# A change to a kernel

A Trainium2 kernel in Tile for eight cores. Each change is traced through the code before it is run; then its result is given, and at the end why.

## The inputs

From the reference program:

~~~python
kernel_name = 'mk_conv_attn_hybrid_d2_conv_nhwc96_b0d37e'
~~~

The reference program's inputs, by name, type and shape, before any split over the cores:

~~~text
x: bfloat16 [4, 64, 64, 96]
L0_conv_ln_gamma: bfloat16 [96]
L0_conv_ln_beta: bfloat16 [96]
L0_conv_W_in: bfloat16 [96, 4896]
L0_conv_b_in: bfloat16 [4896]
L0_conv_W_out: bfloat16 [96, 96]
L0_conv_b_out: bfloat16 [96]
L1_attn_Wqkv: bfloat16 [96, 288]
L1_attn_bqkv: bfloat16 [288]
L1_attn_Wff: bfloat16 [96, 96]
L1_attn_bff: bfloat16 [96]
L1_ffn_W1: bfloat16 [384, 96]
L1_ffn_b1: bfloat16 [384]
L1_ffn_W2: bfloat16 [96, 384]
L1_ffn_b2: bfloat16 [96]
~~~

## The kernel

This version passes the check below.

~~~python
import numpy as np
import ml_dtypes
import concourse.bass as bass
from concourse import mybir
from concourse.libnrt import get_dma_mask_from_physical, logical_to_physical_core_id
from concourse.libnrt import PhysicalAddress
BF = mybir.dt.bfloat16
F32 = mybir.dt.float32
F16 = mybir.dt.float16
U16 = mybir.dt.uint16
AL = mybir.AluOpType
AF = mybir.ActivationFunctionType
ET = mybir.EngineType
LNEXP = "natural_log_exp_and_others"
NU = 24
PLAN = ((0, 2, 0, 0, 128), (2, 4, 1, 0, 128), (4, 6, 2, 0, 128), (6, 7, 3, 0, 64), (7, 8, 3, 64, 64))
ONE_BF2 = float(np.array([1, 1], ml_dtypes.bfloat16).view(np.float32)[0])
ONE_HF2 = float(np.array([1, 1], np.float16).view(np.float32)[0])
C = 96
H = 48
T = 4096
CH = 512
NCH = T // CH
NG = 4
GRP = 512
MAGIC = float(3 * 2 ** 30)
def input_shard_spec():
    return {"x": (("core_a", "core_b"), None, None, None)}
def _tables():
    bf = np.zeros((128, 128 + 144 + 96 + 96 + 64 + 96 + 64 * 12), np.float32)
    off = {}
    pos = 0
    def put(name, arr):
        nonlocal pos
        off[name] = (pos, arr.shape[0], arr.shape[1])
        bf[: arr.shape[0], pos:pos + arr.shape[1]] = arr
        pos += arr.shape[1]
    put("ident", np.eye(128, dtype=np.float32))
    ind = np.zeros((128, 144), np.float32)
    for cg in range(3):
        for p in range(128):
            ind[p, cg * 48 + cg * 16 + p // 8] = 1.0
    put("ind", ind)
    j = -1.0 / 96.0
    jhi = float(np.float32(j).astype(ml_dtypes.bfloat16))
    put("jhi", np.full((96, 96), jhi, np.float32))
    put("jlo", np.full((96, 96), j - jhi, np.float32))
    oh = np.zeros((96, 64), np.float32)
    for k in range(8):
        oh[:, k * 8 + k] = 1.0
    put("oh", oh)
    hm = np.zeros((96, 96), np.float32)
    for h in range(6):
        hm[h * 16:(h + 1) * 16, h * 16:(h + 1) * 16] = 16.0
    put("hm", hm)
    sel = np.zeros((8, 8 * 96), np.float32)
    for k in range(8):
        sel[k, k * 96:(k + 1) * 96] = 1.0
    put("sel", sel)
    f = np.zeros((96, 288), np.float32)
    f[:, 0:96] = np.eye(96) - 1.0 / 96.0
    for c in range(96):
        g = c // 3
        f[g * 3:(g + 1) * 3, 96 + c] = 1.0 / 3.0
    f[:, 192:288] = np.eye(96)
    return bf.astype(ml_dtypes.bfloat16), off, f
def kernel(tc, ins, outs):
    nc = tc.nc
    out = outs[0]
    x = ins["x"]
    tab, off, ftab = _tables()
    tab_d = nc.inline_tensor(tab, name="tab_bf")
    ftab_d = nc.inline_tensor(ftab, name="tab_f32")
    one_d = (nc.inline_tensor(np.ones((1, T), ml_dtypes.bfloat16), name="one_bf"),
             nc.inline_tensor(np.ones((1, T), np.float16), name="one_hf"))
    W_in, b_in = ins["L0_conv_W_in"], ins["L0_conv_b_in"]
    with (
        tc.sbuf_pool(name="const", bufs=1) as cp,
        tc.sbuf_pool(name="work", bufs=2) as wp,
    ):
        yo = cp.tile([H, NG * GRP], BF, name="yo")
        s1o = cp.tile([C, C], BF, name="s1o")
        gath = cp.tile([128, 8, NG, 384], BF, name="gath")
        with tc.collective(
            replica_groups=[list(range(8))],
            shared_outs=[yo[:], s1o[:], gath[:]],
            sems=6 + NG,
        ) as cc, tc.manual_schedule():
            body(nc, tc, cc, ins, out, x, tab, off, tab_d, ftab_d, one_d, W_in, b_in,
                 cp, wp, yo, s1o, gath)
def peer(arm, rank):
    logical = arm.logical - arm.logical % 8 + rank
    phys = logical_to_physical_core_id(logical, arm.node_id_4)
    pa = PhysicalAddress.from_phys(phys, node_id=arm.node_id_4)
    return pa, get_dma_mask_from_physical(arm.pa.phys, phys)
def body(nc, tc, cc, ins, out, x, tab, off, tab_d, ftab_d, one_d, W_in, b_in,
         cp, wp, yo, s1o, gath):
    nc.scalar.preload_act_table_set(LNEXP)
    ones = cp.tile([128, 512], BF, name="ones")
    nc.vector.memset(ones[:].bitcast(F32), ONE_BF2)
    tabs = cp.tile([128, tab.shape[1]], BF, name="tabs")
    nc.sync.dma_start(out=tabs[:, 0:128], in_=tab_d[:, 0:128])
    xt = cp.tile([128, 8, 4, C], BF, name="xt")
    xv = x.rearrange("b h w c -> (b h w) c").rearrange("(m p j) c -> p m j c", p=128, j=4)
    for i, eng in enumerate((nc.scalar, nc.sync, nc.scalar, nc.sync)):
        eng.dma_start(out=xt[:, 2 * i:2 * i + 2], in_=xv[:, 2 * i:2 * i + 2])
    nc.scalar.dma_start(out=tabs[:, 128:], in_=tab_d[:, 128:])
    ftabs = cp.tile([C, 288], F32, name="ftabs")
    nc.gpsimd.dma_start(out=ftabs[:], in_=ftab_d[:, :])
    def K(name):
        o, r, n = off[name]
        return tabs[0:r, o:o + n]
    ident = K("ident")
    i96 = ident[0:C, 0:C]
    hb_sp = nc.sync.partition_id() % 2
    hb_pe = nc.tensor.partition_id() % 2
    NW = 3 * H + 3 * 768
    W = cp.tile([128, NW], BF, name="W")
    nc.vector.memset(W[C:128, :].bitcast(F32), 0.0)
    b_in2 = b_in.rearrange("(o n) -> o n", o=1)
    big_in = W_in[:, 3 * C:].rearrange("c (k n) -> c k n", k=3)
    big_b = b_in2[:, 3 * C:].rearrange("c (k n) -> c k n", k=3)
    for base, dst in ((2 * C, 0), (0, H)):
        nc.sync.dma_start(out=W[0:C, dst:dst + H], in_=W_in[:, bass.ds(hb_sp * H + base, H)])
        nc.sync.dma_start(out=W[C:C + 1, dst:dst + H], in_=b_in2[:, bass.ds(hb_sp * H + base, H)])
    Wv = W[:, 3 * H:].rearrange("c (k n) -> c k n", k=3)
    nc.sync.dma_start(out=Wv[0:C], in_=big_in[:, :, bass.ds(hb_sp * 768, 768)])
    nc.sync.dma_start(out=Wv[C:C + 1], in_=big_b[:, :, bass.ds(hb_sp * 768, 768)])
    nc.sync.dma_start(out=W[0:C, 2 * H:3 * H], in_=W_in[:, bass.ds(hb_sp * H + C, H)])
    nc.sync.dma_start(out=W[C:C + 1, 2 * H:3 * H], in_=b_in2[:, bass.ds(hb_sp * H + C, H)])
    AO, BO, CO = 3 * H, 3 * H + 768, 3 * H + 1536
    xT = cp.tile([128, T], BF, name="xT")
    xn = cp.tile([128, T], F16, name="xn")
    nc.vector.memset(xT[C:128, :].bitcast(F32), ONE_BF2)
    ua = cp.tile([128, NG * GRP], BF, name="ua")
    gam8 = cp.tile([8, C], BF, name="gam8")
    nc.gpsimd.dma_start(out=gam8[:], in_=ins["L0_conv_ln_gamma"].rearrange("(o n) -> o n", o=1).to_broadcast([8, C]))
    betab = cp.tile([C, 1], BF, name="betab")
    nc.gpsimd.dma_start(out=betab[:], in_=ins["L0_conv_ln_beta"].rearrange("(n o) -> n o", o=1))
    w1 = cp.tile([128, 3, C], BF, name="w1")
    nc.gpsimd.dma_start(out=w1[:], in_=ins["L1_ffn_W1"].rearrange("(b p) c -> p b c", p=128))
    w2 = cp.tile([C, 384], BF, name="w2")
    nc.gpsimd.dma_start(out=w2[:], in_=ins["L1_ffn_W2"][:, :])
    b1 = cp.tile([128, 3, 1], BF, name="b1")
    nc.gpsimd.dma_start(out=b1[:], in_=ins["L1_ffn_b1"].rearrange("(b p o) -> p b o", p=128, o=1))
    b2 = cp.tile([128, C], BF, name="b2")
    nc.gpsimd.dma_start(out=b2[:], in_=ins["L1_ffn_b2"].rearrange("(o n) -> o n", o=1).to_broadcast([128, C]))
    Ib = cp.tile([128, C], BF, name="Ib")
    nc.vector.memset(Ib[C:128, :], 0.0)
    nc.gpsimd.dma_start(out=Ib[0:C, :], in_=tab_d[0:C, 0:C])
    nc.gpsimd.dma_start(out=Ib[C:C + 1, :], in_=ins["L0_conv_b_out"].rearrange("(o n) -> o n", o=1))
    Wqkv = cp.tile([128, 288], BF, name="Wqkv")
    nc.vector.memset(Wqkv[C:128, :], 0.0)
    nc.gpsimd.dma_start(out=Wqkv[0:C, :], in_=ins["L1_attn_Wqkv"][:, :])
    nc.gpsimd.dma_start(out=Wqkv[C:C + 1, :], in_=ins["L1_attn_bqkv"].rearrange("(o n) -> o n", o=1))
    Wff = cp.tile([C, C], BF, name="Wff")
    nc.gpsimd.dma_start(out=Wff[:], in_=ins["L1_attn_Wff"][:, :])
    bff = cp.tile([1, C], BF, name="bff")
    nc.gpsimd.dma_start(out=bff[:], in_=ins["L1_attn_bff"].rearrange("(o n) -> o n", o=1))
    nc.gpsimd.memset(xn[C:128, :].bitcast(F32), ONE_HF2)
    nc.gpsimd.memset(ua[C:128, :].bitcast(F32), ONE_BF2)
    Wo = cp.tile([H, 2, C], BF, name="Wo")
    nc.sync.dma_start(out=Wo[:, 0, :], in_=ins["L0_conv_W_out"][bass.ds(hb_sp * H, H), :])
    nc.sync.dma_start(out=Wo[:, 1, :], in_=ins["L0_conv_W_out"][bass.ds(H - hb_sp * H, H), :])
    eps = cp.tile([128, 2], F32, name="eps")
    nc.vector.memset(eps[:, 0:1], 1e-5)
    nc.vector.memset(eps[:, 1:2], 1e-3)
    du = cp.tile([C, T + 1], F16, name="du")
    nc.vector.memset(du[:, 0:1], 0.0)
    gd = cp.tile([H, T], F16, name="gd")
    ysb = [cp.tile([H, 2, 4 * p[4]], BF, name="ysb%d" % i) for i, p in enumerate(PLAN)]
    xo = cp.tile([128, NG * GRP], BF, name="xo")
    t_tok = cp.tile([128, NG, 4, C], F32, name="t_tok")
    u_tok = [cp.tile([PLAN[i][4], 4, C + 1], BF, name="u_tok%d" % i) for i in range(len(PLAN))]
    for u in u_tok:
        nc.gpsimd.memset(u[:, :, C:C + 1], 1.0)
    M = cp.tile([128, C], BF, name="M")
    nc.vector.memset(M[C:128, :], 0.0)
    W1T = cp.tile([C, 3, 128], F16, name="W1T")
    W2T = cp.tile([128, 3, C], F16, name="W2T")
    b1f = cp.tile([128, 3], F32, name="b1f")
    b2h = cp.tile([128, C], F16, name="b2h")
    WqT = cp.tile([C, C + 1], BF, name="WqT")
    s1 = cp.tile([C, C], BF, name="s1")
    n1 = cp.tile([C, C], BF, name="n1")
    e97 = cp.tile([1, C + 1], BF, name="e97")
    nc.vector.memset(e97[:], 0.0)
    nc.vector.memset(e97[:, C:C + 1], 1.0)
    def q_mul(ap16):
        u = ap16.bitcast(U16)
        nc.vector.tensor_scalar(u, u, MAGIC, MAGIC, AL.add, AL.subtract)
    def moments(src, n, name):
        bs = wp.tile([n, 4, 6], F32, name=name + "b")
        mv = wp.tile([n, 4, 2], F32, name=name + "m")
        for q in range(4):
            nc.vector.bn_stats(bs[:, q, :], src[:, q, :])
        for q in range(4):
            nc.vector.bn_aggr(mv[:, q, :], bs[:, q, :])
        return mv
    def rstd(mv, n, name):
        lv = wp.tile([n, 4], F32, name=name + "l")
        nc.scalar.activation(lv[:], mv[:, :, 1], AF.Ln, bias=eps[0:n, 0:1])
        r = wp.tile([n, 4], F32, name=name + "r")
        nc.scalar.activation(r[:], lv[:], AF.Exp, scale=-0.5)
        return r
    def center(dst, src, mv, r):
        for q in range(4):
            nc.vector.tensor_scalar(dst[:, q, :], src[:, q, :], mv[:, q, 0:1], r[:, q:q + 1], AL.subtract, AL.mult)
    idh = cp.tile([128, 128], F16, name="idh")
    nc.gpsimd.tensor_copy(idh[:], ident)
    Gs = cp.tile([C + 1, C + 1], F16, name="Gs")
    Hs = cp.tile([C + 1, C], BF, name="Hs")
    with (
        tc.psum_pool(name="psb", bufs=2) as psb,
        tc.psum_pool(name="psm", bufs=1) as psm,
    ):
        scan_phase(**{k: v for k, v in locals().items()})
    with tc.psum_pool(name="pst", bufs=1) as pst:
        tail_phase(**{k: v for k, v in locals().items() if k not in ("psb", "psm")})
def scan_phase(nc, tc, cc, ins, cp, wp, psb, psm, yo, s1o, xt, K, ident, i96, hb_pe, W, AO, BO, CO,
               gam8, betab, Wo, Ib, Wqkv, Wff, bff, w1, w2, b1, b2, eps, ones, xT, xn, ua, du, gd, ysb, xo, t_tok, u_tok,
               M, W1T, W2T, b1f, b2h, WqT, s1, n1, e97, q_mul, moments, rstd, center, Gs, Hs, ftabs, hb_sp, **_):
    def big(shape, dt, name):
        return psb.tile(shape, dt, name=name, tag="big")
    def misc(shape, name, dt=F32):
        return psm.tile(shape, dt, name=name, tag="misc", bufs=2)
    def warm(n):
        p = misc([128, CH], "warm")
        for _ in range(n):
            nc.tensor.matmul(p[:], ones[:, 0:128], ones[:], start=True, stop=True)
    warm(7)
    bst = cp.tile([C, 8, 6], F32, name="bst")
    for m in range(8):
        tp = big([C, 4, 128], BF, "tp") if m % 2 else misc([C, 4, 128], "tp", BF)
        for j in range(4):
            nc.tensor.transpose(tp[:, j, :], xt[:, m, j, :], ident)
        nc.vector.bn_stats(bst[:, m, :], tp[:].rearrange("c j p -> c (j p)"))
        nc.scalar.copy(xT[0:C, m * CH:(m + 1) * CH].rearrange("c (p j) -> c j p", j=4), tp[:])
    nc.sync.dma_start(out=xo[:].rearrange("c (k h w) -> c k h w", h=1, w=256),
                      in_=xT[:].rearrange("c (k h w) -> c k h w", h=2, w=256)[:, :, bass.ds(hb_sp, 1), :])
    st = cp.tile([C, 8], F32, name="st")
    nc.vector.bn_aggr(st[:, 0:2], bst[:].rearrange("c a b -> c (a b)"))
    nc.vector.scalar_tensor_tensor(st[:, 1:2], st[:, 0:1], st[:, 0:1], st[:, 1:2], AL.mult, AL.add)
    warm(3)
    gs = misc([C, 2], "gs")
    nc.tensor.matmul(gs[:], ftabs[:, 96:192], st[:, 0:2], start=True, stop=True)
    nc.vector.tensor_copy(st[:, 2:4], gs[:])
    nc.vector.scalar_tensor_tensor(st[:, 4:5], st[:, 2:3], st[:, 2:3], st[:, 3:4], AL.mult, AL.subtract)
    nc.scalar.activation(st[:, 5:6], st[:, 4:5], AF.Ln, bias=eps[0:C, 0:1], scale=-1.0)
    nc.scalar.activation(st[:, 6:7], st[:, 5:6], AF.Exp, scale=-0.5)
    W1 = cp.tile([128, C], F16, name="Wcen")
    nc.vector.memset(W1[C:128, :], 0.0)
    nc.vector.scalar_tensor_tensor(st[:, 7:8], st[:, 2:3], -1.0, st[:, 6:7], AL.mult, AL.mult)
    nc.vector.tensor_scalar(W1[0:C, :], ftabs[:, 0:96], st[:, 6:7], None, AL.mult)
    warm(7)
    po = misc([1, C], "po")
    nc.tensor.matmul(po[:], st[:, 7:8], ftabs[:, 0:96], start=True, stop=True)
    nc.vector.tensor_copy(W1[C:C + 1, :], po[:])
    selg = cp.tile([8, 8, C], F16, name="selg")
    nc.gpsimd.tensor_tensor(selg[:], K("sel").rearrange("p (a b) -> p a b", a=8),
                            gam8[:, None, :].to_broadcast([8, 8, C]), AL.mult)
    betaf = cp.tile([C, 1], F32, name="betaf")
    nc.gpsimd.tensor_copy(betaf[:], betab[:])
    oh = K("oh").rearrange("p (a b) -> p a b", a=8)
    vs = psm.tile([8, CH], F32, name="vs", tag="kv", bufs=1)
    sqs = []
    def square_sum(i):
        for j in range(2):
            m = 2 * i + j
            nc.tensor.matmul(vs[:], oh[:, m, :], sqs[i][:, j, :], start=(m == 0), stop=(m == 7))
    for i in range(4):
        zp = big([C, 2, CH], F32, "zp")
        for j in range(2):
            m = 2 * i + j
            nc.tensor.matmul(zp[:, j, :], W1[:], xT[:, m * CH:(m + 1) * CH], start=True, stop=True)
        sq = wp.tile([C, 2, CH], BF, name="sq")
        nc.scalar.activation(sq[:], zp[:], AF.Square)
        nc.vector.tensor_copy(xn[0:C, 2 * i * CH:2 * (i + 1) * CH].rearrange("c (a b) -> c a b", a=2), zp[:])
        sqs.append(sq)
        if i:
            square_sum(i - 1)
    warm(2)
    square_sum(3)
    warm(5)
    lv = wp.tile([8, CH], F32, name="lv", bufs=1)
    nc.scalar.activation(lv[:], vs[:], AF.Ln, bias=eps[0:8, 1:2], scale=1.0 / 96.0)
    rf = wp.tile([8, CH], F16, name="rf", bufs=1)
    nc.scalar.activation(rf[:], lv[:], AF.Exp, scale=-0.5)
    w1h = cp.tile([128, 3, C], F16, name="w1h")
    w1b = cp.tile([128, 3, C], BF, name="w1b")
    w2h = cp.tile([C, 384], F16, name="w2h")
    w2b = cp.tile([C, 384], BF, name="w2b")
    b1h = cp.tile([128, 3], F16, name="b1h")
    for h_, o_ in ((w1h[:], w1[:]), (w2h[:], w2[:]), (b1h[:], b1[:, :, 0]), (b2h[:], b2[:])):
        nc.vector.tensor_copy(h_, o_)
    for h_ in (w1h, w2h, b1h, b2h):
        q_mul(h_[:])
    nc.vector.tensor_copy(w1b[:], w1h[:])
    nc.vector.tensor_copy(w2b[:], w2h[:])
    nc.vector.tensor_copy(b1f[:], b1h[:])
    def weights(b):
        tp = misc([C, 128], "tw1", BF)
        nc.tensor.transpose(tp[:], w1b[:, b, :], ident)
        tp2 = misc([128, C], "tw2", BF)
        nc.tensor.transpose(tp2[:], w2b[:, b * 128:(b + 1) * 128], i96)
        yield
        nc.scalar.copy(W1T[:, b, :], tp[:])
        nc.scalar.copy(W2T[:, b, :], tp2[:])
    def wq():
        tq = misc([C, C + 1], "tq", BF)
        nc.tensor.transpose(tq[:], Wqkv[0:C + 1, 0:C], ident[0:C + 1, 0:C + 1])
        yield
        nc.scalar.copy(WqT[:], tq[:])
    def scale(m):
        sl = slice(m * CH, (m + 1) * CH)
        rb = misc([C, CH], "rb")
        nc.tensor.matmul(rb[:], selg[:, m, :], rf[:], start=True, stop=True)
        yield
        nc.vector.tensor_tensor(xn[0:C, sl], xn[0:C, sl], rb[:], AL.mult)
    def shift(m):
        yield
        sl = slice(m * CH, (m + 1) * CH)
        eng = nc.vector if m < 2 else nc.gpsimd
        eng.tensor_scalar(xn[0:C, sl], xn[0:C, sl], 1.0, betaf[:], AL.mult, AL.add)
    def delta(m):
        sl = slice(m * CH, (m + 1) * CH)
        dup = misc([C, CH], "dup")
        nc.tensor.matmul(dup[:], W[:, 0:C], xn[:, sl], start=True, stop=True)
        yield
        nc.scalar.copy(du[:, m * CH + 1:(m + 1) * CH + 1], dup[:])
    def gate(m):
        sl = slice(m * CH, (m + 1) * CH)
        gp = misc([H, CH], "gp")
        nc.tensor.matmul(gp[:], W[:, C:C + H], xn[:, sl], start=True, stop=True)
        yield
        gsb[m] = wp.tile([H, CH], F16, name="gsb")
        nc.scalar.activation(gsb[m][:], gp[:], AF.Sigmoid)
    def gate_mul(m):
        yield
        sl = slice(m * CH, (m + 1) * CH)
        nc.vector.tensor_tensor(gd[:, sl], gsb[m][:], du[0:H, m * CH + 1:(m + 1) * CH + 1], AL.mult)
    rows, gsb = {}, {}
    def spread(m):
        yield
        c0 = m * CH
        dbc = wp.tile([128, 3, CH], F16, name="dbc")
        ubc = wp.tile([128, 3, CH], F16, name="ubc")
        for cg in range(3):
            nc.sync.dma_start(out=dbc[:, cg, :],
                              in_=du[cg * 16:(cg + 1) * 16, c0:c0 + CH].rearrange("(a o) t -> a o t", o=1).to_broadcast([16, 8, CH]))
            nc.sync.dma_start(out=ubc[:, cg, :],
                              in_=du[H + cg * 16:H + (cg + 1) * 16, c0 + 1:c0 + 1 + CH].rearrange("(a o) t -> a o t", o=1).to_broadcast([16, 8, CH]))
        rows[m] = dbc, ubc
    ind = K("ind").rearrange("p (a b) -> p a b", a=3)
    a_s, b_s, c_s, ap_, bp_, g_, cg_, yp_ = ({} for _ in range(8))
    groups = ((AO, "pa", a_s, 3), (BO, "pb", b_s, 3), (CO, "pc", c_s, 4))
    def proj(k, which):
        m, cg = divmod(k, 3)
        c0 = m * CH
        for base, name, dst, bufs in groups[which]:
            p = big([128, 2, CH], F32, name)
            for sh in range(2):
                o = base + cg * 256 + sh
                nc.tensor.matmul(p[:, sh, :], W[:, o:o + 255:2], xn[:, c0:c0 + CH], start=True, stop=True)
            dst[k] = wp.tile([128, 2, CH], F16, name=name + "s", bufs=bufs)
            nc.scalar.copy(dst[k][:], p[:])
    def mul_a(k):
        m, cg = divmod(k, 3)
        ap_[k] = wp.tile([128, 2, CH], F16, name="ap_")
        nc.vector.tensor_tensor(ap_[k][:], a_s.pop(k)[:], rows[m][0][:, cg:cg + 1, :].to_broadcast([128, 2, CH]), AL.mult)
    def mul_b(k):
        m, cg = divmod(k, 3)
        bp_[k] = wp.tile([128, 2, CH], F16, name="bp_", bufs=3)
        nc.gpsimd.tensor_tensor(bp_[k][:], b_s.pop(k)[:], rows[m][1][:, cg:cg + 1, :].to_broadcast([128, 2, CH]), AL.mult)
    def scan(k, sh):
        if sh == 0:
            g_[k] = wp.tile([128, 2, CH], BF, name="g%d" % (k % 3))
        init = 0.0 if k < 3 else g_[k - 3][:, sh, CH - 1:CH]
        nc.vector.tensor_tensor_scan(g_[k][:, sh, :], ap_[k][:, sh, :], bp_[k][:, sh, :], init, AL.mult, AL.add)
    def mul_c(k):
        cg_[k] = wp.tile([128, 2, CH], BF, name="cgp", bufs=3)
        eng = nc.vector if k % 3 == 0 or k >= 22 else nc.gpsimd
        eng.tensor_tensor(cg_[k][:], c_s.pop(k)[:], g_[k][:], AL.mult)
    def total(k):
        m, cg = divmod(k, 3)
        if cg == 0:
            yp_[m] = psm.tile([H, CH], F32, name="yp", tag="y", bufs=1)
        for sh in range(2):
            nc.tensor.matmul(yp_[m][:], ind[:, cg, :], cg_[k][:, sh, :],
                             start=(cg == 0 and sh == 0), stop=(cg == 2 and sh == 1))
    def finish(m):
        c0 = m * CH
        i = next(i for i, p in enumerate(PLAN) if p[0] <= m < p[1])
        o = (m - PLAN[i][0]) * 256
        nc.vector.tensor_tensor(ysb[i][:, :, o:o + 256],
                                yp_[m][:].rearrange("c (h w) -> c h w", h=2),
                                gd[:, c0:c0 + CH].rearrange("c (h w) -> c h w", h=2), AL.mult)
    def send(i):
        yield
        k0, k1 = PLAN[i][0:2]
        for arm in tc.SwitchCoreId([ET.Pool], n=128):
            r = arm.logical % 8
            pa, mask = peer(arm, r ^ 1)
            cc.remote_dma(yo[:, k0 * 256:k1 * 256], ysb[i][:, 1 - r % 2, :], remote_sem=cc.sems[i],
                          pid=pa.pnc, routing_id=pa.rid, dma_engine_mask=mask)
    def arrive(i):
        yield
        k0, k1 = PLAN[i][0:2]
        cc.wait_inc(cc.sems[i], 16, acquire=[yo[:, k0 * 256:k1 * 256]])
    gram = [None]
    parts = {}
    def post_sum(i):
        k0, k1, grp, p0, n = PLAN[i]
        tp = parts[i, "tp"] = misc([n, 4, C], "tps")
        for q in range(4):
            c0, c1 = k0 * 256 + q, k1 * 256
            nc.tensor.matmul(tp[:, q, :], xo[:, c0:c1:4], Ib[:], start=True, stop=False)
            nc.tensor.matmul(tp[:, q, :], ysb[i][:, bass.ds(hb_pe, 1), q::4], Wo[:, 0, :], start=False, stop=False)
            nc.tensor.matmul(tp[:, q, :], yo[:, c0:c1:4], Wo[:, 1, :], start=False, stop=True)
        yield
        nc.scalar.copy(t_tok[p0:p0 + n, grp], tp[:])
        parts[i, "mv"] = moments(tp, n, "pu")
    def post_rstd(i):
        yield
        parts[i, "r"] = rstd(parts[i, "mv"], PLAN[i][4], "pu")
    def post_norm(i):
        yield
        center(u_tok[i][:, :, 0:C], parts[i, "tp"], parts[i, "mv"], parts[i, "r"])
    def post_gram(i):
        k0, k1, grp, p0, n = PLAN[i]
        if gram[0] is None:
            gram[0] = psm.tile([C + 1, C + 1], F32, name="gram", tag="kv", bufs=1)
        for q in range(4):
            nc.tensor.matmul(gram[0][:], u_tok[i][:, q, :], u_tok[i][:, q, :],
                             start=(i == 0 and q == 0), stop=(i == len(PLAN) - 1 and q == 3))
        ut = misc([C, 4, n], "ut", BF)
        for q in range(4):
            nc.tensor.transpose(ut[:, q, :], u_tok[i][:, q, 0:C], ident[0:n, 0:n])
        yield
        nc.scalar.copy(ua[0:C, grp * GRP:(grp + 1) * GRP].rearrange("c (q p) -> c q p", q=4)[:, :, p0:p0 + n], ut[:])
    jobs = {}
    def at(slot, fn, *args):
        jobs.setdefault(slot, []).append((fn, args))
    def table():
        yield
        nc.scalar.preload_act_table_set(LNEXP)
    for m in range(2, 8):
        at(m - 2, scale, m)
        at(m - 1, shift, m)
        at(m, delta, m)
        at(3 * m - 3, spread, m)
    for m in range(8):
        s = m if m < 2 else 7 + m // 2
        at(s, gate, m)
        at(s + 1, gate_mul, m)
    at(12, table)
    for b in range(3):
        at(14 + b, weights, b)
    at(17, wq)
    for i, s in enumerate((9, 14, 20, 23, 25)):
        for d, fn in enumerate((send, arrive, post_sum, post_rstd, post_norm, post_gram)):
            at(s + d, fn, i)
    def run(fn, *args):
        for _ in fn(*args):
            pass
    run(scale, 0)
    run(shift, 0)
    run(delta, 0)
    run(spread, 0)
    run(scale, 1)
    run(shift, 1)
    proj(0, slice(0, 3))
    run(delta, 1)
    run(spread, 1)
    proj(1, slice(0, 3))
    mul_b(0)
    mul_a(0)
    last = max(jobs)
    NEED = {"weights": 2}
    NEED.update(dict.fromkeys(("shift", "gate_mul", "spread", "send", "arrive", "post_rstd", "post_norm", "table"), 0))
    for k in range(last + 1):
        if k + 2 < NU:
            proj(k + 2, slice(0, 1))
        if 0 <= k - 2 < NU:
            total(k - 2)
        now = []
        for fn, args in jobs.get(k, ()):
            need = NEED.get(fn.__name__, 1)
            while now and sum(n for _, n in now) + need > 2:
                next(now.pop(0)[0], None)
            job = fn(*args)
            next(job, None)
            now.append((job, need))
        if k + 2 < NU:
            proj(k + 2, slice(1, 3))
        if k < NU:
            scan(k, 0)
        if k + 1 < NU:
            mul_b(k + 1)
            mul_a(k + 1)
        if k < NU:
            scan(k, 1)
        if 0 <= k - 1 < NU:
            mul_c(k - 1)
        if 0 <= k - 2 < NU and (k - 2) % 3 == 2:
            finish((k - 2) // 3)
        for job, _ in now:
            next(job, None)
    nc.scalar.mul(Gs[:], gram[0][:], 1.0 / 64.0)
    hp = misc([C + 1, C], "hp")
    nc.tensor.matmul(hp[:], Gs[:], Wqkv[0:C + 1, C:2 * C], start=True, stop=True)
    nc.scalar.copy(Hs[:], hp[:])
    sp = misc([C, C], "sp")
    nc.tensor.matmul(sp[:], Wqkv[0:C + 1, 2 * C:3 * C], Hs[:], start=True, stop=True)
    nc.vector.tensor_tensor(s1[:], sp[:], K("hm"), AL.mult)
    for arm in tc.SwitchCoreId([ET.Pool], n=128):
        pa, mask = peer(arm, (arm.logical % 8) ^ 1)
        cc.remote_dma(s1o[:], s1[:], remote_sem=cc.sems[5], pid=pa.pnc, routing_id=pa.rid, dma_engine_mask=mask)
    cc.wait_inc(cc.sems[5], 16, acquire=[s1o[:]])
    n1p = misc([C, C], "n1p")
    nc.tensor.matmul(n1p[:], s1[:], Wff[:], start=True, stop=False)
    nc.tensor.matmul(n1p[:], s1o[:], Wff[:], start=False, stop=True)
    nc.vector.tensor_copy(n1[:], n1p[:])
    mp = misc([C + 1, C], "mp")
    nc.tensor.matmul(mp[:], WqT[:], n1[:], start=True, stop=False)
    nc.tensor.matmul(mp[:], e97[:], bff[:], start=False, stop=True)
    nc.vector.tensor_copy(M[0:C + 1, :], mp[:])
def tail_phase(nc, tc, cc, out, cp, wp, pst, gath, t_tok, ua, M, W1T, W2T, b1f, b2h, idh,
               q_mul, moments, rstd, center, **_):
    ov = out.rearrange("b h w c -> b (h w c)").rearrange("b (k h q e) -> b k h q e", k=8, h=2, q=64)
    def group(grp):
        hold = {}
        def attend():
            t2p = pst.tile([128, 4, C], F32, name="t2p", bufs=2)
            for q in range(4):
                o = grp * GRP + q * 128
                nc.tensor.matmul(t2p[:, q, :], ua[:, o:o + 128], M[:], start=True, stop=True)
            t2 = hold["t2"] = wp.tile([128, 4, C], F32, name="t2", bufs=4)
            nc.vector.tensor_tensor(t2[:], t2p[:], t_tok[:, grp], AL.add)
            hold["mv"] = moments(t2, 128, "fu")
        def normal():
            r = rstd(hold["mv"], 128, "fu")
            xk = hold["xk"] = wp.tile([128, 4, C], F16, name="xk")
            center(xk, hold["t2"], hold["mv"], r)
            q_mul(xk[:])
        def turn():
            xp = pst.tile([C, 4, 128], F16, name="xp")
            for q in range(4):
                nc.tensor.transpose(xp[:, q, :], hold["xk"][:, q, :], idh[:])
            hold["xq"] = wp.tile([C, GRP], F16, name="xq")
            nc.scalar.copy(hold["xq"][:].rearrange("c (q p) -> c q p", q=4), xp[:])
        def hidden():
            h1 = wp.tile([128, 3, GRP], F16, name="h1", bufs=1)
            h2 = hold["h2"] = wp.tile([128, 3, GRP], F16, name="h2")
            for b in range(3):
                hp = pst.tile([128, GRP], F32, name="hp", bufs=3)
                nc.tensor.matmul(hp[:], W1T[:, b, :], hold["xq"][:], start=True, stop=True)
                nc.scalar.copy(h1[:, b, :], hp[:])
                if b == 0:
                    nc.scalar.activation(h2[:, b, :], h1[:, b, :], AF.Relu, bias=b1f[:, b:b + 1])
                else:
                    nc.vector.tensor_scalar(h2[:, b, :], h1[:, b, :], b1f[:, b:b + 1], 0.0, AL.add, AL.max)
            q_mul(h2[:])
        def final():
            h2 = hold["h2"]
            yq = pst.tile([128, 4, C], F32, name="yq", bufs=2)
            for q in range(4):
                for b in range(3):
                    nc.tensor.matmul(yq[:, q, :], h2[:, b, q * 128:(q + 1) * 128], W2T[:, b, :],
                                     start=(b == 0), stop=(b == 2))
            y1 = wp.tile([128, 4, C], F16, name="y1")
            nc.scalar.copy(y1[:], yq[:])
            y2 = wp.tile([128, 4, C], F16, name="y2")
            nc.gpsimd.tensor_tensor(y2[:], y1[:], b2h[:, None, :].to_broadcast([128, 4, C]), AL.add)
            fin = hold["fin"] = gath[:, 0, grp, :]
            nc.gpsimd.tensor_tensor(fin.rearrange("p (a b) -> p a b", a=4), hold["t2"][:], y2[:], AL.add)
        def ship():
            fin = hold["fin"]
            sem = cc.sems[6 + grp]
            for arm in tc.SwitchCoreId([ET.Pool, ET.SP], n=128):
                r = arm.logical % 8
                if r == 0:
                    cnt = 0
                    for s in range(1, 8):
                        ps = logical_to_physical_core_id(arm.logical + s, arm.node_id_4)
                        cnt += bin(get_dma_mask_from_physical(ps, arm.pa.phys)).count("1")
                    cc.wait_inc(sem, cnt, acquire=[gath[:]])
                    for kk in range(2):
                        for h in range(2):
                            nc.sync.dma_start(out=ov[:, 2 * grp + kk, h].rearrange("b q e -> q b e"),
                                              in_=gath[kk * 64:(kk + 1) * 64, h:8:2, grp, :])
                else:
                    pa, mask = peer(arm, 0)
                    cc.remote_dma(gath[:, r, grp, :], fin, remote_sem=sem,
                                  pid=pa.pnc, routing_id=pa.rid, dma_engine_mask=mask)
        return [attend, normal, turn, hidden, final, ship]
    stages = [group(grp) for grp in range(NG)]
    for step in range(NG + 5):
        for grp in range(NG):
            if 0 <= step - grp < 6:
                stages[grp][step - grp]()
~~~

## The check

Each version is built for the chip and then run in the instruction-level simulator with its race detector on. The run must end, and the outputs must be finite and agree with the reference within bounds. A version can fail by a data race, a semaphore race, a deadlock, NaN or inf, wrong values, a read of memory that it has not written, or a refusal by the build. The simulator fills memory that was never written with NaN and refuses most reads of bytes that still belong to an earlier tile. Tile gives a tile its slot at its first write; tiles of one tag take their slots in the order in which the code first writes them, while other ready work may be reordered; a deadlock over slots is found when the kernel is built.

## Change 1, to the kernel above

~~~diff
--- before.py
+++ after.py
@@ -80,10 +80,12 @@
     ):
         yo = cp.tile([H, NG * GRP], BF, name="yo")
         s1o = cp.tile([C, C], BF, name="s1o")
-        gath = cp.tile([128, 8, NG, 384], BF, name="gath")
+        gath = [cp.tile([128, 8, 384], BF, name="gath%d" % g) for g in range(NG)]
+        for g in gath:
+            nc.gpsimd.memset(g[:].rearrange("p a b -> p (a b)").bitcast(F32), 0.0)
         with tc.collective(
             replica_groups=[list(range(8))],
-            shared_outs=[yo[:], s1o[:], gath[:]],
+            shared_outs=[yo[:], s1o[:], *[g[:] for g in gath]],
             sems=6 + NG,
         ) as cc, tc.manual_schedule():
             body(nc, tc, cc, ins, out, x, tab, off, tab_d, ftab_d, one_d, W_in, b_in,
@@ -418,8 +420,8 @@
             nc.tensor.matmul(tp[:, q, :], ysb[i][:, bass.ds(hb_pe, 1), q::4], Wo[:, 0, :], start=False, stop=False)
             nc.tensor.matmul(tp[:, q, :], yo[:, c0:c1:4], Wo[:, 1, :], start=False, stop=True)
         yield
+        parts[i, "mv"] = moments(tp, n, "pu")
         nc.scalar.copy(t_tok[p0:p0 + n, grp], tp[:])
-        parts[i, "mv"] = moments(tp, n, "pu")
     def post_rstd(i):
         yield
         parts[i, "r"] = rstd(parts[i, "mv"], PLAN[i][4], "pu")
@@ -433,6 +435,9 @@
         for q in range(4):
             nc.tensor.matmul(gram[0][:], u_tok[i][:, q, :], u_tok[i][:, q, :],
                              start=(i == 0 and q == 0), stop=(i == len(PLAN) - 1 and q == 3))
+        yield
+    def post_turn(i):
+        k0, k1, grp, p0, n = PLAN[i]
         ut = misc([C, 4, n], "ut", BF)
         for q in range(4):
             nc.tensor.transpose(ut[:, q, :], u_tok[i][:, q, 0:C], ident[0:n, 0:n])
@@ -457,9 +462,10 @@
     for b in range(3):
         at(14 + b, weights, b)
     at(17, wq)
-    for i, s in enumerate((9, 14, 20, 23, 25)):
-        for d, fn in enumerate((send, arrive, post_sum, post_rstd, post_norm, post_gram)):
-            at(s + d, fn, i)
+    for i, s in enumerate((9, 13, 19, 22, 25)):
+        for d, fn in enumerate((send, arrive, post_sum, post_rstd, post_norm, post_gram, post_turn)):
+            if fn is not post_turn or i < 4:
+                at(s + d, fn, i)
     def run(fn, *args):
         for _ in fn(*args):
             pass
@@ -477,7 +483,7 @@
     mul_a(0)
     last = max(jobs)
     NEED = {"weights": 2}
-    NEED.update(dict.fromkeys(("shift", "gate_mul", "spread", "send", "arrive", "post_rstd", "post_norm", "table"), 0))
+    NEED.update(dict.fromkeys(("shift", "gate_mul", "spread", "send", "arrive", "post_rstd", "post_norm", "post_gram", "table"), 0))
     for k in range(last + 1):
         if k + 2 < NU:
             proj(k + 2, slice(0, 1))
@@ -516,6 +522,7 @@
     for arm in tc.SwitchCoreId([ET.Pool], n=128):
         pa, mask = peer(arm, (arm.logical % 8) ^ 1)
         cc.remote_dma(s1o[:], s1[:], remote_sem=cc.sems[5], pid=pa.pnc, routing_id=pa.rid, dma_engine_mask=mask)
+    run(post_turn, 4)
     cc.wait_inc(cc.sems[5], 16, acquire=[s1o[:]])
     n1p = misc([C, C], "n1p")
     nc.tensor.matmul(n1p[:], s1[:], Wff[:], start=True, stop=False)
@@ -572,30 +579,34 @@
             nc.scalar.copy(y1[:], yq[:])
             y2 = wp.tile([128, 4, C], F16, name="y2")
             nc.gpsimd.tensor_tensor(y2[:], y1[:], b2h[:, None, :].to_broadcast([128, 4, C]), AL.add)
-            fin = hold["fin"] = gath[:, 0, grp, :]
+            fin = gath[grp][:, 0, :]
             nc.gpsimd.tensor_tensor(fin.rearrange("p (a b) -> p a b", a=4), hold["t2"][:], y2[:], AL.add)
-        def ship():
-            fin = hold["fin"]
-            sem = cc.sems[6 + grp]
-            for arm in tc.SwitchCoreId([ET.Pool, ET.SP], n=128):
-                r = arm.logical % 8
-                if r == 0:
+        return attend, normal, turn, hidden, final
+    def ship(grp):
+        for arm in tc.SwitchCoreId([ET.Pool], n=128):
+            r = arm.logical % 8
+            if r == 0:
+                if grp > 0:
                     cnt = 0
                     for s in range(1, 8):
                         ps = logical_to_physical_core_id(arm.logical + s, arm.node_id_4)
                         cnt += bin(get_dma_mask_from_physical(ps, arm.pa.phys)).count("1")
-                    cc.wait_inc(sem, cnt, acquire=[gath[:]])
-                    for kk in range(2):
-                        for h in range(2):
-                            nc.sync.dma_start(out=ov[:, 2 * grp + kk, h].rearrange("b q e -> q b e"),
-                                              in_=gath[kk * 64:(kk + 1) * 64, h:8:2, grp, :])
-                else:
-                    pa, mask = peer(arm, 0)
-                    cc.remote_dma(gath[:, r, grp, :], fin, remote_sem=sem,
-                                  pid=pa.pnc, routing_id=pa.rid, dma_engine_mask=mask)
-        return [attend, normal, turn, hidden, final, ship]
+                    cc.wait_inc(cc.sems[5 + grp], cnt, acquire=[gath[grp - 1][:]])
+            elif grp < NG:
+                pa, mask = peer(arm, 0)
+                cc.remote_dma(gath[grp][:, r, :], gath[grp][:, 0, :], remote_sem=cc.sems[6 + grp],
+                              pid=pa.pnc, routing_id=pa.rid, dma_engine_mask=mask)
+        if grp > 0:
+            for kk in range(2):
+                for h in range(2):
+                    eng = nc.sync if h == 0 or grp < NG else nc.scalar
+                    eng.dma_start(out=ov[:, 2 * grp - 2 + kk, h].rearrange("b q e -> q b e"),
+                                  in_=gath[grp - 1][kk * 64:(kk + 1) * 64, h:8:2, :])
     stages = [group(grp) for grp in range(NG)]
-    for step in range(NG + 5):
-        for grp in range(NG):
-            if 0 <= step - grp < 6:
-                stages[grp][step - grp]()
+    for step in range(NG + 6):
+        for lag in (1, 3, 0, 4, 2):
+            grp = step - lag
+            if 0 <= grp < NG:
+                stages[grp][lag]()
+        if step >= 5:
+            ship(step - 5)
~~~

### Trace

1. The diff, hunk by hunk.
 - `gath` becomes four tiles `[128, 8, 384]`, zeroed on Pool and listed in `shared_outs`.
 - `post_sum`: `moments` now comes before the copy to `t_tok`; both read the `misc` tile `tps`.
 - `post_gram` gains a `yield`; the transposes into `ut` become `post_turn`.
 - Starts go from 9, 14, 20, 23, 25 to 9, 13, 19, 22, 25; `post_turn` for i < 4 lands at s+6.
 - `NEED` of `post_gram` becomes 0.
 - `run(post_turn, 4)` sits after the `s1o` send.
 - Tail: `fin` is `gath[grp][:, 0, :]`; `ship` waits for the preceding group; output DMAs leave the switch and run on every core, the last group's partly on `nc.scalar`; the stage order is 1, 3, 0, 4, 2.

2. Bytes and legality of `gath`. Before, 8·4·384·2 = 24576 bytes per partition; now 4·6144 = 24576. The memset view has 3072 bf16, or 1536 fp32, on 128 partitions in SBUF, which Pool may write. Space does not move.

3. Does each early `send` follow its `finish`? `finish(m)` runs at k = 3m+4: m = 3 at 13, m = 5 at 19, m = 6 at 22, m = 7 at 25. `send` does nothing before its `yield`, and the closing `for job, _ in now` comes after `finish`. Could the pop loop advance it early? Slot 13 holds `post_norm(0)` and `send(1)`, need 0. Slot 19 holds `post_turn(1)` and `send(2)`, need 1. Slot 22 has need 0, and slot 25 has `post_turn(2)`, `post_rstd(3)`, `send(4)`, need 1. None exceeds 2, so each `ysb[i]` is complete when sent. `arrive` is one slot later and `post_sum` two, so `yo` is acquired before its matmuls.

4. The two `misc` slots. A `tps` tile lives from slot s+2 until `center` at s+4.
 - i = 0: 11 to 13, no other `misc` tile.
 - i = 1: 15 to 17. Slot 15 runs `weights(1)` (two tiles), pops it, then `ut(0)` and `tps(1)`: two.
 - Slot 16 runs `weights(2)`, need 2, while `tps(1)` is still held: three tiles wanted.
 - Slot 17: `tq` beside `tps(1)`: two.
 - i = 2: 21 to 23, alone. i = 3: 24 to 26, with `ut(2)` at 25: two. i = 4: 27 to 29, with `ut(3)` at 28: two.
 Only slot 16 exceeds the count; `need` does not count a tile held from an earlier slot.

5. Does slot 16 lock up? `tps(1)` holds one slot, and `tw1` takes the other, freed by the copy of `ut(0)`. `tw2` needs a third. `tps(1)` is freed by `center`, which needs `post_rstd(1)` on ACT, written after `nc.scalar.copy(W2T[:, b, :], tp2[:])`; that way lies a cycle. The other way is `tw1`: its reader `nc.scalar.copy(W1T[:, b, :], tp[:])` depends only on `tw1`'s transpose. In the written order, ACT copies of `pb` and `pc` stand before it, and their matmuls stand after `tw2`'s transpose on PE. A strictly written order would therefore close a cycle. By the stated slot rule only first writes of one tag keep code order, while other ready work may be reordered: the `pb`, `pc` matmuls have tag `big`, and the `W1T` copy becomes ready without `tw2`. Then `tw1`'s slot frees and `tw2` takes it. What `tc.manual_schedule()` changes in this is not printed, so this place remains the chief risk.

6. `post_sum` order. DVE `bn_stats` and the ACT copy both read the finished `tps` bank. The Trainium skill's PSUM page says concurrent ScalarE and VectorE reads of one bank × quadrant collide; both reads go through one tile, and Tile serializes two engines on a bank within a tensor. The values do not depend on which comes first.

7. `post_gram` and `post_turn`. `center` writes `u_tok[i]` at s+4, the gram matmuls are at s+5, the transposes at s+6. For i = 4 gram is at 30, which is `last`, before `Gs` reads it. `run(post_turn, 4)` then uses one `misc` tile between `sp` and `n1p`, each with its reader written before two later allocations. The column range of `ua` for p0 = 64 is written before the tail reads it.

8. Tail buffers under order 1, 3, 0, 4, 2. At step 4: `normal(3)`, `hidden(1)`, `final(0)`, `turn(2)`. `xk` has groups 2 and 3 live: two slots. `h2` has 0 and 1: two. `xq(1)` is read by `hidden(1)` before `xq(2)` is written. `mv(3)`, from step 3, is read first. `t2` has four slots for four groups. PSUM is t2p 2 + xp 1 + hp 3 + yq 2 = 8 banks, unchanged.

9. `ship`. `final(0)` is at step 4, `ship(0)` at step 5; `final(3)` at 7, `ship(3)` at 8; `ship(4)` at step 9, the last of `range(10)`. Peers raise `cc.sems[6 + grp]`; core 0 at `ship(grp+1)` waits on `cc.sems[5 + (grp+1)]`, the same one, with the count of all seven senders. Indices run 6 to 9 of 10. The DMA after the switch reads `gath[grp-1]`, which the wait names in `acquire`, so Tile has the dependency from Pool to SP or ACT.

10. Are bytes unwritten on cores 1 to 7? Their output DMAs read columns 1 to 7, which no peer fills; the memset wrote zeros, and column 0 is `fin`. Those cores previously wrote no `out`, so the result must come from core 0. The memset precedes entry to the collective that names the tiles, so a peer's write into them follows.

11. Weighing. Sends, semaphores, tail slots and initialisation close. The riskiest new access is `tw2` in slot 16 beside `tps(1)`; the `W1T` copy that frees `tw1` closes it, provided ready work may move past the blocked transpose. The forecast is a pass, with a slot deadlock as the alternative.

Verdict before the run: it passes the check (chance of passing: 60 in 100).

### Result

The version deadlocked.

~~~text
concourse.bass_interp.DeadlockException: Deadlock detected!
Tile tw2_1334 (needed by I-1335, InstMatmult from kernel.py::307) is waiting for a slot of tag 'misc' of pool 'psm' (bufs=2); all of that tag's slots are held by tps_1281, tw1_1332.
If the tiles on a line above must be live at the same time, raise bufs= for their tag or give some of them another tag.
Core 0, ins I-1337, InstMatmult from kernel.py::366 deadlocked waiting for instruction I-1335, InstMatmult from kernel.py::307 to start in instruction I-1337
Core 0, ins I-1338, InstMatmult from kernel.py::366 deadlocked waiting for instruction I-1337, InstMatmult from kernel.py::366 to start in instruction I-1338
Core 0, ins I-1340, InstTensorCopy from kernel.py::368 deadlocked waiting for instruction I-1338, InstMatmult from kernel.py::366 to complete in instruction I-1340
Core 0, ins I-1340, InstTensorCopy from kernel.py::368 deadlocked waiting for instruction I-1337, InstMatmult from kernel.py::366 to complete in instruction I-1340
Core 0, ins I-1342, InstMatmult from kernel.py::366 deadlocked waiting for instruction I-1337, InstMatmult from kernel.py::366 to start in instruction I-1342
Core 0, ins I-1345, InstTensorCopy from kernel.py::368 deadlocked waiting for instruction I-1342, InstMatmult 
~~~

## Trying a fix

Steps 4 and 5 found it: slot 16's `tw2` lacks a slot because `tps_1281` and `tw1_1332` hold both. PE stays in written order: the 366 matmuls wait for I-1335 to start. Start 13 set it off. `weights(2)` can follow `center` of `tps(1)` in slot 17.

~~~diff
--- before.py
+++ after.py
@@ -461,5 +461,5 @@
     at(12, table)
     for b in range(3):
-        at(14 + b, weights, b)
+        at((14, 15, 18)[b], weights, b)
     at(17, wq)
     for i, s in enumerate((9, 13, 19, 22, 25)):
~~~

In slot 18 `tps(1)` and `tq` already have their readers written in slot 17, so `tw1` and `tw2` fit. `spread(7)` and `post_gram(1)` there take no `misc` tile, and `ut(1)` follows in slot 19 after both copies. Slots 15 and 17 stay within two. `W1T` and `W2T` are read only in the tail. The remaining risk is the tail, which a deadlock may have hidden: output DMAs after the switch. A pass is expected. Chance of passing: 80 in 100.

The patched version passed the check.

The run confirms that the deadlock is gone and that no second fault stood behind it in the check; the patched version was not run on a chip. The patch cures the fault. It keeps the whole change and gives up only the early place of `weights(2)`, two slots later. The pop loop still counts no tile held from an earlier slot, so another move of jobs can bring the fault back.

## Why change 1 failed

The deciding rule is that an engine's later work does not pass a blocked instruction here. It comes from the message, where a matmul of `proj` waits for the `tw2` transpose to start, and it fits `tc.manual_schedule()`. On ACT the `W1T` copy is written behind the copies of those matmuls, so `tw1` cannot be freed first.

Before the change `post_sum(1)` ran in slot 16 itself, where the pop loop finished `weights(2)` first.

On a chip. The build stops while the instructions are being ordered, so no program exists and nothing reaches a chip.

The trace in hindsight. Step 5 went wrong. It wrote that "A strictly written order would therefore close a cycle", then dismissed this with "other ready work may be reordered: the `pb`, `pc` matmuls have tag `big`". It assumed, unchecked, that PE could run those matmuls ahead of the blocked transpose. The printed `tc.manual_schedule()` around `body` was the sign that the written order of each engine stands; step 5 named it and set it aside. Step 11 carried the same assumption into its forecast of a pass.

Step 9 is loose where it has core 0 wait at `ship` and the dependency run from Pool: as called here, `cc.wait_inc` itself executes nothing and holds no engine; it declares a count. Core 0's later reads of `gath[grp - 1]` wait for it, the reads after the switch for the largest count over the arms. Its conclusion stands: the patched version keeps that `ship` and passes.

To carry over. When jobs are moved between slots of a kernel under `tc.manual_schedule()`, count every tile of a shared tag held over from an earlier slot, and where the count exceeds `bufs`, follow each engine's written order to see whether the release stands behind the blocked instruction.
